# A change to a kernel

A Trainium2 kernel in raw Bass. Each change is traced through the code before it is run; then its result is given, and at the end why.

## The inputs

From the reference program:

~~~python
kernel_name = 'mk_adj_resnorm_d2_adj_r2_572d19'
_drawn_inputs = setup_inputs
def setup_inputs(seed: int=0):
    np.random.seed(seed)
    _w = jnp.asarray
    def _rec_inputs():
        import jax
        import jax.numpy as jnp
        _gk = jax.random.key(seed)
        x = -0.0002928 + 1 * jax.random.normal(jax.random.fold_in(_gk, 1), (8192, 128), jnp.float32)
        _a = jax.random.bernoulli(jax.random.fold_in(_gk, 2), 0.00195312, (8192, 8192))
        _a = jnp.logical_or(_a, jnp.swapaxes(_a, -1, -2))
        _a = jnp.logical_or(_a, jnp.eye(8192, dtype=bool))
        adj = _a.astype(jnp.int32)
        return (x, adj)
    x, adj = _rec_inputs()
    def _L0_gnn_setup():
        import jax, jax.numpy as jnp
        import numpy as np
        N = 8192
        F_IN = 128
        F_OUT = 128
        key = jax.random.key(seed)
        k1, k2, k3 = jax.random.split(key, 3)
        x = jax.random.normal(k1, (N, F_IN), dtype=jnp.float32)
        adj = jax.random.randint(k2, (N, N), 0, 2, dtype=jnp.int32)
        stdv = np.sqrt(6.0 / (2 * F_IN + F_OUT)).astype(np.float32)
        weight = jax.random.uniform(k3, (2 * F_IN, F_OUT), dtype=jnp.float32, minval=-stdv, maxval=stdv)
        bias = jnp.zeros((F_OUT,), dtype=jnp.float32)
        return {'x': x, 'adj': adj, 'weight': weight, 'bias': bias}
    _L0_gnn_all = _L0_gnn_setup()
    _L0_gnn_in = {k: v for k, v in _L0_gnn_all.items() if k in ('weight', 'bias')}
    del _L0_gnn_all
    def _L1_gnn_setup():
        import jax, jax.numpy as jnp
        import numpy as np
        N, IN_DIM, OUT_DIM = (4096, 128, 128)
        key = jax.random.key(seed)
        k1, k2, k3, k4 = jax.random.split(key, 4)
        x = jax.random.normal(k1, (N, IN_DIM), dtype=jnp.float32)
        adj = jax.random.randint(k2, (N, N), 0, 2, dtype=jnp.int32)
        W = jax.random.normal(k3, (OUT_DIM, IN_DIM), dtype=jnp.float32) / np.sqrt(IN_DIM)
        a = jax.random.normal(k4, (2 * OUT_DIM,), dtype=jnp.float32) / np.sqrt(2 * OUT_DIM)
        return {'x': x, 'adj': adj, 'W': W, 'a': a}
    _L1_gnn_all = _L1_gnn_setup()
    _L1_gnn_in = {k: v for k, v in _L1_gnn_all.items() if k in ('W', 'a')}
    del _L1_gnn_all
    return {'x': x, 'adj': adj, 'L0_gnn_weight': _L0_gnn_in['weight'], 'L0_gnn_bias': _L0_gnn_in['bias'], 'L1_gnn_W': _L1_gnn_in['W'], 'L1_gnn_a': _L1_gnn_in['a']}
def setup_inputs(seed=0):
    import zlib
    import numpy as np
    out = dict(_drawn_inputs(seed))
    spreads = {'L0_gnn_bias': (0.0, 0.1)}
    factors = {}
    for name, (base, spread) in spreads.items():
        noise = np.random.default_rng([zlib.crc32(name.encode()), seed]).standard_normal(out[name].shape)
        drawn = base * np.exp(spread * noise) if base else spread * noise
        out[name] = jnp.asarray(drawn.astype(out[name].dtype))
    for name, factor in factors.items():
        out[name] = (out[name] * factor).astype(out[name].dtype)
    return out
~~~

## The kernel

This version passes the check below. Parts that the changes do not touch are left out, as marked.

~~~python
import itertools
import math
from contextlib import ExitStack
import concourse.bass as bass
from concourse import mybir
def bass_two_graph_layers(
    nc: bass.Bass,
    x: bass.AP,
    adj: bass.AP,
    w0: bass.AP,
    b0: bass.AP,
    w1: bass.AP,
    a1: bass.AP,
    out: bass.AP,
):
    fp32, fp16, fp8 = mybir.dt.float32, mybir.dt.float16, mybir.dt.float8e4
    i32, u32 = mybir.dt.int32, mybir.dt.uint32
    ALU, ACT, AX = mybir.AluOpType, mybir.ActivationFunctionType, mybir.AxisListType
    N, F = x.shape
    P = 128
    QUAD = 32
    NQ = P // QUAD
    BYTES = 4
    JQ = N // NQ
    NB = JQ // (QUAD * BYTES)
    NBLK = NB * BYTES
    TILES = N // P
    GROUP = 4
    GROUPS = TILES // GROUP
    TW = NB * P
    SLOTS = 6
    CHECKS = 2
    QUARTERS = 4
    QBLK = NBLK // QUARTERS
    HCOLS = F + 1
    XCOLS = 2 * F + 2
    LO = F + 1
    COUNT = F
    FIRST_INLINE = 3
    EARLY = FIRST_INLINE * GROUP
    CATCH = 12
    CAUGHT = [2, 3, 3]
    CTILES = GROUP * len(CAUGHT)
    CWORDS = P * max(CAUGHT)
    def bands_of(g):
        return g - 1 if g >= FIRST_INLINE else 0
    def done_of(g):
        return bands_of(g) if g >= FIRST_INLINE else CAUGHT[g]
    XSCALE = 4096.0
    X_MAX, X_MIN = 15.0, 2.0 ** -14
    W_SHIFT = 8.0 * math.log(2.0)
    E_ABOVE = 3.0 * math.log(2.0)
    W_CAP = W_SHIFT + E_ABOVE + 0.01
    E_BELOW = 7.0
    W_NORM2 = 7.0
    EPS = 1e-5
    EDGE = [128.0, 128.0, 192.0, 144.0]
    KEPT_BIT = [4, 6, 2, 0]
    KEPT = [1 << bit for bit in KEPT_BIT]
    FOREIGN = 0x8A
    UNPACKED_BIT, UNPACKED = 4, 2.0 ** -5
    BIT_SCALE = [UNPACKED / edge for edge in EDGE]
    PAIRS = GROUPS // 2 - 1
    def every_byte(b):
        return b * 0x01010101
    turns = [(GROUP * 0 + c) for c in range(GROUP)]
    for g in range(1, GROUPS // 2):
        for c in range(GROUP):
            turns += [GROUP * g + c, GROUP * (GROUPS - g) + c]
    turns += [GROUP * (GROUPS // 2) + c for c in range(GROUP)]
    loads = []
    for t in turns:
        if t // GROUP not in loads:
            loads.append(t // GROUP)
    turn_of = {t: u for u, t in enumerate(turns)}
    VERDICT = 8
    order_of = {g: j for j, g in enumerate(loads)}
    def last_turn(j):
        return turn_of[GROUP * loads[j] + GROUP - 1]
    def store_of(g):
        return g // 2 if g < 2 * PAIRS else g - PAIRS
    def stored_bit(g, c):
        return KEPT_BIT[c] + (g % 2 if g < 2 * PAIRS else 0)
    STORES = store_of(GROUPS - 1) + 1
    KEEP_UNTIL = {1: 8, 0: 12}
    store_order = [2, 3, 1, 4, 5, 0, 6, 7, 8]
    stored_at = {n: place for place, n in enumerate(store_order)}
    packed_dram = nc.dram_tensor("packed_adj", (STORES, P, TW), u32, kind="Internal").ap()
    part_dram = nc.dram_tensor("partial_sums", (GROUPS, P, GROUP * HCOLS), fp32, kind="Internal").ap()
    h_dram = nc.dram_tensor("g_h_rows", (N, HCOLS), fp32, kind="Internal").ap()
    x1_dram = nc.dram_tensor("g_x1_rows", (N, F), fp32, kind="Internal").ap()
    e_dram = nc.dram_tensor("g_e_row", (TILES, P), fp32, kind="Internal").ap()
    adj_chunks = adj.rearrange("i (a j) -> (i a) j", a=NQ)
    x_quarters = x.rearrange("(a s b w c) f -> s a w b (c f)", a=NQ, s=QUARTERS, b=NB // QUARTERS, w=QUAD, c=BYTES)
    out_groups = out.rearrange("(a g w c) f -> g a w c f", a=NQ, w=QUAD, c=BYTES)
    adj_tiles = adj.rearrange("(t p) j -> t p j", p=P)
    x_tiles = x.rearrange("(t p) f -> t p f", p=P)
    h_tiles = h_dram.rearrange("(t p) f -> t p f", p=P)
    x1_tiles = x1_dram.rearrange("(t p) f -> t p f", p=P)
    e_tiles = e_dram.rearrange("t (p o) -> t p o", o=1)
    e_row = e_dram.rearrange("(o t) p -> o (t p)", o=1)
    out_tiles = out.rearrange("(t p) f -> t p f", p=P)
    ctx = ExitStack()
    with ctx:
        def sb(name, shape, dt):
            return ctx.enter_context(nc.sbuf_tensor(name, shape, dt))
        def ps(name):
            return ctx.enter_context(nc.psum_tensor(name, [P, 512], fp32))
        def sem(name):
            return ctx.enter_context(nc.semaphore(name))
        adj_in = sb("adj_in", [P, SLOTS, JQ], i32)
        edges = sb("edges", [P, 2, 2, JQ], fp8)
        edgesT = sb("edgesT", [P, 2, TW], u32)
        packed = sb("packed", [P, 2, TW], u32)
        parts0 = sb("parts0", [P, NBLK, XCOLS], fp16)
        parts1 = sb("parts1", [P, NBLK, XCOLS], fp16)
        x_all = sb("x_all", [P, NBLK, F], fp32)
        partial = sb("partial", [P, 2, GROUP, HCOLS], fp32)
        h_row = sb("h_row", [P, 2, GROUP, HCOLS], fp32)
        stray = sb("stray", [P, TW // CHECKS], u32)
        agg_lo = sb("agg_lo", [P, HCOLS], fp32)
        agg = sb("agg", [P, F], fp32)
        part_lo = sb("part_lo", [P, HCOLS], fp32)
        zsum = part_lo
        z = sb("z", [P, 2, F], fp32)
        xT_late = sb("xT_late", [P, GROUP, P], fp32)
        catT = xT_late[:, 0:2, :].rearrange("p c i -> p (c i)")
        x1T = sb("x1T", [P, P], fp32)
        stats = sb("stats", [P, 2, 6], fp32)
        mean_var = sb("mean_var", [P, 2, 2], fp32)
        std = sb("std", [P, 2], fp32)
        rstd = sb("rstd", [P, 2], fp32)
        eps = sb("eps", [P, 1], fp32)
        rcount = sb("rcount", [P, 1], fp32)
        e_all = sb("e_all", [P, TILES], fp32)
        w0_sb = sb("w0_sb", [P, 2, F], fp32)
        w0_self = sb("w0_self", [P, F], fp32)
        w1_sb = sb("w1_sb", [P, F], fp32)
        w1T = sb("w1T", [P, HCOLS], fp32)
        a2_sb = sb("a2_sb", [P, 1], fp32)
        bias = sb("bias", [P, F], fp32)
        ident = sb("ident", [P, P], fp32)
        ones = sb("ones", [1, P], fp32)
        chunk = sb("chunk", [P, 1], u32)
        x_big = sb("x_big", [P, NBLK], fp32)
        gate = sb("gate", [P, 8], fp32)
        okay = sb("okay", [P, 4], fp32)
        top = sb("top", [1, 4], fp32)
        verdict = sb("verdict", [1, 4], fp32)
        flag = sb("flag", [1, 1], i32)
        shift = sb("shift", [P, 1], fp32)
        top_row = sb("top_row", [P, 1], fp32)
        adj_flat = adj_in[:, :, :].rearrange("p s j -> p (s j)")
        packed_in = adj_flat[:, 0:4 * TW].bitcast(u32).rearrange("p (s w) -> p s w", s=4)
        part_in = adj_flat[:, 4 * TW:4 * TW + 5 * GROUP * HCOLS].bitcast(fp32).rearrange("p (s n) -> p s n", s=5)
        y_out = edges[:, :, :, :].rearrange("p h r j -> p (h r j)").bitcast(fp32)\
            .rearrange("p (s c f) -> p s c f", s=4, c=GROUP)
        words_of_turn = [edgesT[:, 0, :], edgesT[:, 1, :], packed[:, 1, :], packed[:, 0, :]]
        def late_blocks(first, last):
            return parts1[:, first:last, :].rearrange("p n f -> p (n f)").bitcast(u32)
        words_of_pair = [late_blocks(48, 64)[:, 0:TW], late_blocks(32, 48)[:, 0:TW]] + [packed[:, 1, :]] * (PAIRS - 2)
        CBLOCK = 20
        late = late_blocks(CBLOCK, 32)
        sizes = [2 * CWORDS, GROUP * HCOLS, HCOLS]
        ends = list(itertools.accumulate(sizes))
        c_words = late[:, 0:ends[0]].rearrange("p (k w) -> p k w", k=2)
        c_part = late[:, ends[0]:ends[1]].bitcast(fp32).rearrange("p (c f) -> p c f", c=GROUP)
        c_lo = late[:, ends[1]:ends[2]].bitcast(fp32)
        g_adj = adj_flat[:, 0:N]
        g_rows = x_all[:, :, :].rearrange("p n f -> p (n f)")
        g_mat = parts1[:, :, :].rearrange("p n f -> p (n f)").bitcast(fp32).rearrange("p (n f) -> p n f", f=HCOLS)
        g_e = parts0[:, :, :].rearrange("p n f -> p (n f)").bitcast(fp32)[:, 0:N]
        g_blockT = edgesT[:, 0, 0:8 * P].bitcast(fp32).rearrange("p (s i) -> p s i", s=2)
        g_x = xT_late[:, 2, :]
        g_x1_row = xT_late[:, 3, :]
        g_h_row = h_row[:, 0, 0, :]
        g_y = y_out[:, 0, 0, :]
        ps_agg = [ps("ps_agg0"), ps("ps_agg1")]
        ps_part = ps("ps_part")
        ps_catT = ps("ps_catT")
        ps_y = ps("ps_y")
        ps_x1T = ps("ps_x1T")
        ps_h = ps("ps_h")
        ps_small = ps("ps_small")
        sums = [ps_agg[0], ps_agg[1], ps_part, ps_y]
        ps_caught = ps_small
        xT = partial[:, :, :, :].rearrange("p s c f -> p (s c f)")[:, 0:2 * GROUP * P]\
            .rearrange("p (s c i) -> p s c i", s=2, c=GROUP)
        ps_xT = [ps_catT, ps_x1T]
        ps_u = [ps_y, ps_h]
        ps_v = [ps_part, ps_agg[1]]
        ps_xT_late, ps_v_late = ps_catT, ps_y
        g_banks = [ps_agg[1], ps_small]
        s_xfirst = sem("x_first_words_landed")
        s_x = [sem(f"x_landed{s}") for s in range(QUARTERS)]
        s_xp = [sem(f"x_lower_landed{s}") for s in range(QUARTERS)]
        s_const = sem("w0_landed")
        s_bias = sem("bias_landed")
        s_const1 = sem("w1_and_a_landed")
        s_fill = sem("constants_filled")
        s_id = sem("ident_cleared")
        s_w1T = sem("w1T_done")
        s_w1Tc = sem("w1T_copied")
        s_hi0 = sem("u_hi_made")
        s_lo0 = sem("u_lo_made")
        s_xbig = sem("u_extremes_made")
        s_norm = sem("w_norm_made")
        s_adj = [sem(f"adj_landed{s}") for s in range(SLOTS)]
        s_chunk = sem("chunk_numbers_made")
        s_conv = sem("quarter_converted")
        s_tr = sem("quarter_transposed")
        s_check = sem("checked")
        s_pack = sem("tile_packed")
        s_joined = sem("pair_joined")
        s_pkst = sem("packed_stored")
        s_agg = sem("agg_summed")
        s_rdeg = sem("rdegree_made")
        s_aglo = sem("agg_lo_scaled")
        s_part = sem("partial_summed")
        s_partlo = sem("partial_lo_scaled")
        s_partk = sem("partial_made")
        s_partst = sem("partial_stored")
        s_self = sem("w0_self_made")
        s_xT = sem("xT_done")
        s_xTc = [sem("even_xT_copied"), sem("odd_xT_copied")]
        s_u = sem("u_done")
        s_v = sem("v_done")
        s_vkept = sem("v_kept")
        s_xTl = sem("late_xT_done")
        s_xTlc = sem("late_xT_copied")
        s_z = sem("z_made")
        s_bn = sem("bn_made")
        s_stats = sem("stats_made")
        s_std = sem("std_made")
        s_rstd = sem("rstd_made")
        s_x1 = sem("x1_made")
        s_x1T = sem("x1T_done")
        s_x1Tc = sem("x1T_copied")
        s_h = sem("h_done")
        s_hc = sem("h_copied")
        s_max0 = sem("max_made")
        s_max0T = sem("max_transposed")
        s_top0 = sem("band0_max_made")
        s_neg = sem("shift_made")
        s_bc = sem("shift_broadcast")
        s_shift = sem("shift_copied")
        s_e = sem("e_kept")
        s_exponent = sem("exponents_made")
        s_w = sem("weights_made")
        s_wh = sem("weighted_made")
        s_hi1 = sem("weighted_hi_made")
        s_lo1 = sem("weighted_lo_made")
        s_gate = sem("gates_made")
        s_redT = sem("gates_transposed")
        s_top = sem("extremes_made")
        s_vord = sem("verdict_steps")
        s_flag = sem("flag_made")
        s_cunp = sem("caught_words_unpacked")
        s_csum = sem("caught_summed")
        s_clo = sem("caught_lo_copied")
        s_ckept = sem("caught_kept")
        s_cst = sem("caught_stored")
        s_pkld = [sem(f"packed_landed{s}") for s in range(5)]
        s_partld = [sem(f"partial_landed{s}") for s in range(5)]
        s_unp = sem("unpacked")
        s_sum1 = sem("sum1_done")
        s_padd = sem("partial_added")
        s_sum1r = sem("sum1_read")
        s_rden = sem("rdenominator_made")
        s_z1 = sem("z1_made")
        s_bn1 = sem("bn1_made")
        s_st1 = sem("stats1_made")
        s_std1 = sem("std1_made")
        s_rstd1 = sem("rstd1_made")
        s_out = sem("out_made")
        s_outst = [sem(f"out_stored{s}") for s in range(4)]
        s_outl = sem("last_rows_stored")
        g_landed = sem("g_adj_landed")
        g_matl = sem("g_matrix_landed")
        g_ones = sem("g_ones_filled")
        g_made = sem("g_rows_made")
        g_masked = sem("g_exponents_masked")
        g_exp = sem("g_exp_made")
        g_T = sem("g_blocks_transposed")
        g_Tc = sem("g_blocks_copied")
        g_used = sem("g_blocks_used")
        g_agg = sem("g_agg_made")
        g_xrow = sem("g_x_row_landed")
        g_catT = sem("g_catT_done")
        g_catTc = sem("g_catT_copied")
        g_ysum = sem("g_y_done")
        g_stats = sem("g_stats_made")
        g_std = sem("g_std_made")
        g_x1 = sem("g_x1_made")
        g_x1T = sem("g_x1T_done")
        g_x1Tc = sem("g_x1T_copied")
        g_h = sem("g_h_done")
        g_hc = sem("g_h_copied")
        g_hst = sem("g_rows_stored")
        g_out = sem("g_out_made")
        g_outst = sem("g_out_stored")
        g_chain = [sem(f"g_vector_steps{layer}") for layer in range(2)]
        block = ctx.enter_context(nc.Block())
        def wait(eng, semaphore, count):
            if not isinstance(count, int) or count > 0:
                eng.wait_ge(semaphore, count)
        def wait_apart(eng, *waits):
            waits = [(semaphore, count if isinstance(count, int) else eng.to_reg(count)) for semaphore, count in waits]
            eng.wait_ge(s_fill, 1)
            for semaphore, count in waits:
                wait(eng, semaphore, count)
        def on(t, lag):
            return 0 <= t - lag < TILES
        def catching(t):
            return 0 <= t - CATCH < CTILES
        def inline(t):
            return EARLY <= t < TILES
        FIRST_AFTER = [4, 6, 8, 10, 12, 14]
        WARM = [6, 8]
        AHEAD = 2
        def late_group(t):
            return t + 1 if AHEAD <= t + 1 < GROUPS else None
        def contract(eng, bank, words, moving, blocks, first, last):
            rows = words.bitcast(fp8).rearrange("p (b i c) -> p b c i", i=P, c=BYTES)
            cols = moving.shape[2]
            for n in blocks:
                done = eng.matmul(bank[:, 0:cols], rows[:, n // BYTES, n % BYTES, :], moving[:, n, :],
                                  start=(n == first), stop=(n == last))
            return done
        def general_loop(eng, step):
            for layer in range(2):
                step(layer, 0)
                with eng.Fori(1, TILES) as t:
                    step(layer, t)
        def g_before(eng, layer, t):
            if layer == 0:
                wait(eng, g_hc, t)
            elif isinstance(t, int):
                eng.wait_ge(g_hc, TILES)
            else:
                eng.wait_ge(g_out, t)
        def exponents_at(g):
            return GROUP * g + 7 if g > 0 else 9
        def weighted_at(g):
            return exponents_at(g) + 1
        ALL_STORED = [16 * NQ * sum(1 for j in range(GROUPS - 1) if j % 4 == s) for s in range(4)]
        def load_first_words(eng, a):
            eng.dma_start(x_all[QUAD * a:QUAD * (a + 1), 0:BYTES, :].rearrange("p c f -> p (c f)"),
                          x_quarters[0, a][:, 0, :]).then_inc(s_xfirst, 16)
        def load_x(eng, s, a, landed):
            first = 1 if s == 0 else 0
            eng.dma_start(x_all[QUAD * a:QUAD * (a + 1), QBLK * s + BYTES * first:QBLK * (s + 1), :]
                          .rearrange("p (b c) f -> p b (c f)", c=BYTES), x_quarters[s, a][:, first:, :])\
                .then_inc(landed, 16)
        def store_last_rows(eng, a):
            j = GROUPS - 1
            eng.dma_start(out_groups[loads[j], a, :, GROUP - 1, :],
                          y_out[QUAD * a:QUAD * (a + 1), j % 4, GROUP - 1, :]).then_inc(s_outl, 16)
        @block.sync
        def _(sp):
# ... lines 361 to 377 left out
            def store_partial(g):
                sp.wait_ge(s_partk, GROUP * (g + 1) - EARLY)
                wait(sp, s_partst, 16 * (g - FIRST_INLINE))
                sp.dma_start(part_dram[g], partial[:, g % 2, :, :].rearrange("p c f -> p (c f)")).then_inc(s_partst, 16)
            def store_caught(k):
                sp.wait_ge(s_ckept, GROUP * (k + 1))
                sp.dma_start(part_dram[k], c_part[:, :, :].rearrange("p c f -> p (c f)")).then_inc(s_cst, 16)
# ... lines 385 to 409 left out
            def store_rows(j):
                sp.wait_ge(s_out, last_turn(j) + 1)
                for a in range(NQ):
                    sp.dma_start(out_groups[loads[j], a], y_out[QUAD * a:QUAD * (a + 1), j % 4, :, :])\
                        .then_inc(s_outst[j % 4], 16)
# ... lines 415 to 444 left out
            with sp.Else():
                def step(layer, t):
                    g_before(sp, layer, t)
                    if isinstance(t, int) and layer == 0:
                        sp.wait_ge(s_sum1, TILES)
                        sp.dma_start(g_mat[:, :, 0:F], x.rearrange("(n p) f -> p n f", p=P)).then_inc(g_matl, 16)
                    if isinstance(t, int) and layer == 1:
                        sp.wait_ge(g_hst, 48 * TILES)
                        sp.dma_start(g_mat[:, :, 0:F], h_dram[:, 0:F].rearrange("(n p) f -> p n f", p=P))\
                            .then_inc(g_matl, 16)
                        sp.dma_start(g_e, e_row.to_broadcast([P, N])).then_inc(g_matl, 16)
# ... lines 456 to 459 left out
        def _(act):
# ... lines 461 to 468 left out
            def copy_late_xT(j):
                act.wait_ge(s_xTl, j - AHEAD + 1)
                wait(act, s_v, j)
                act.activation(xT_late[:, :, :].rearrange("p c i -> p (c i)"), ps_xT_late[:, :], ACT.Copy)\
                    .then_inc(s_xTlc, 1)
            def copy_even_xT(j):
                act.wait_ge(s_xT, j + 1)
                wait(act, s_u, j - 1)
                if j == 2:
                    act.wait_ge(s_v, 1)
                act.activation(xT[:, 0, :, :].rearrange("p c i -> p (c i)"), ps_xT[0][:, :], ACT.Copy)\
                    .then_inc(s_xTc[0], 1)
            def split_u(j):
                act.wait_ge(s_u, j + 1)
                act.activation(parts0[:, GROUP * j:GROUP * (j + 1), 0:F],
                               ps_u[j % 2][:, :].rearrange("p (c f) -> p c f", c=GROUP), ACT.Copy, scale=XSCALE)\
                    .then_inc(s_hi0, 1)
            def convert(t, r):
                m = NQ * t + r
                act.wait_ge(s_adj[m % SLOTS], 16 * (m // SLOTS + 1))
                wait(act, s_tr, m - NQ + 1)
                act.activation(edges[:, r // 2, r % 2, :], adj_in[:, m % SLOTS, :], ACT.Copy,
                               scale=EDGE[t % GROUP], saturate=False).then_inc(s_conv, 1)
            def copy_x1T(t):
                act.wait_ge(s_x1T, t + 1)
                wait(act, s_h, t)
                act.activation(x1T[:, :], ps_x1T[:, 0:P], ACT.Copy).then_inc(s_x1Tc, 1)
            def copy_h(t):
                act.wait_ge(s_h, t + 1)
                wait(act, s_lo1, t // GROUP - 1)
                act.activation(h_row[:, t // GROUP % 2, t % GROUP, :], ps_h[:, 0:HCOLS], ACT.Copy).then_inc(s_hc, 1)
            def deviation(t):
                act.wait_ge(s_stats, t + 1)
                wait(act, s_rstd, t)
                act.activation(std[:, 0:1], mean_var[:, 0, 1:2], ACT.Sqrt, bias=eps[:, :]).then_inc(s_std, 1)
            def weights(g):
                e = h_row[:, g % 2, :, F]
                act.wait_ge(s_exponent, g + 1)
                act.activation(e, e, ACT.Exp).then_inc(s_w, 1)
            def weighted_hi(g):
# ... lines 509 to 511 left out
                for n in KEEP_UNTIL:
                    if g == KEEP_UNTIL[n]:
                        act.wait_ge(s_pkst, 16 * (stored_at[n] + 1))
                act.activation(parts1[:, GROUP * g:GROUP * (g + 1), 0:HCOLS], h_row[:, g % 2, :, :], ACT.Copy)\
                    .then_inc(s_hi1, 1)
            for j in range(GROUPS + 1):
# ... lines 518 to 525 left out
            for t in range(TILES + 3):
                if on(t + 1, 0) and t > 0:
                    convert(t + 1, 0)
                    convert(t + 1, 1)
                if late_group(t) is not None:
                    copy_late_xT(late_group(t))
                if on(t, 3):
                    copy_x1T(t - 3)
                for g in range(GROUPS - 1):
                    if t == weighted_at(g):
                        weighted_hi(g)
                if on(t, 1):
                    deviation(t - 1)
                for g in range(GROUPS - 1):
                    if t == exponents_at(g):
                        weights(g)
                if on(t + 1, 0):
                    convert(t + 1, 2)
                    convert(t + 1, 3)
                if on(t, 3):
                    copy_h(t - 3)
            weights(GROUPS - 1)
            weighted_hi(GROUPS - 1)
            for u in range(TILES):
                act.wait_ge(s_st1, u + 1)
                wait(act, s_rstd1, u - 1)
                act.activation(std[:, u % 2:u % 2 + 1], mean_var[:, u % 2, 1:2], ACT.Sqrt, bias=eps[:, :])\
                    .then_inc(s_std1, 1)
            act.wait_ge(s_out, TILES)
            store_last_rows(act, 2)
            store_last_rows(act, 3)
            act.wait_ge(s_flag, 1)
            general = act.value_load(flag[0:1, 0:1], min_val=0, max_val=1)
            with act.If(general == 0):
                pass
            with act.Else():
                def step(layer, t):
                    u = TILES * layer + t
                    if layer == 1:
                        act.wait_ge(g_masked, t + 1)
                        act.activation(g_rows, g_rows, ACT.Exp, bias=shift[:, :]).then_inc(g_exp, 1)
                    for c in range(NBLK // 4):
                        act.wait_ge(g_T, NBLK // 4 * u + c + 1)
                        wait(act, g_used, NBLK // 4 * u + c - 1)
                        act.activation(g_blockT[:, c % 2, :], g_banks[c % 2][:, :], ACT.Copy).then_inc(g_Tc, 1)
                    if layer == 0:
                        act.wait_ge(g_catT, t + 1)
                        act.activation(catT[:, :], ps_catT[:, 0:2 * P], ACT.Copy).then_inc(g_catTc, 1)
                    act.wait_ge(g_stats, u + 1)
                    act.activation(std[:, 0:1], mean_var[:, 0, 1:2], ACT.Sqrt, bias=eps[:, :]).then_inc(g_std, 1)
                    if layer == 0:
                        act.wait_ge(g_x1T, t + 1)
                        act.activation(x1T[:, :], ps_x1T[:, 0:P], ACT.Copy).then_inc(g_x1Tc, 1)
                        act.wait_ge(g_h, t + 1)
                        wait(act, g_hst, 48 * t)
                        act.activation(g_h_row, ps_h[:, 0:HCOLS], ACT.Copy).then_inc(g_hc, 1)
                general_loop(act, step)
        @block.tensor
        def _(pe):
            def transpose_x(j):
                if j == 0:
                    pe.wait_ge(s_xfirst, 16 * NQ)
                elif j < QUARTERS:
                    pe.wait_ge(s_x[0], 16 * NQ)
                else:
                    pe.wait_ge(s_x[j // QUARTERS], 16 * 2)
                    pe.wait_ge(s_xp[j // QUARTERS], 16 * 2)
                wait(pe, s_xTc[j % 2], j // 2)
                for c in range(GROUP):
                    last = pe.transpose(ps_xT[j % 2][:, c * P:(c + 1) * P], x_all[:, GROUP * j + c, :], ident[:, :])
                last.then_inc(s_xT, 1)
            def dense(j):
                pe.wait_ge(s_xTc[j % 2], j // 2 + 1)
                wait(pe, s_lo0, j - 1)
                for c in range(GROUP):
                    last = pe.matmul(ps_u[j % 2][:, c * F:(c + 1) * F], xT[:, j % 2, c, :], w0_sb[:, 0, :],
                                     start=True, stop=True)
                last.then_inc(s_u, 1)
            def dense_self(j):
                if j == 0:
                    pe.wait_ge(s_self, 1)
                for c in range(GROUP):
                    last = pe.matmul(ps_v[j][:, c * F:(c + 1) * F], xT[:, j, c, :], w0_self[:, :],
                                     start=True, stop=True)
                last.then_inc(s_v, 1)
            def late_transpose_x(j):
                wait(pe, s_xTlc, j - AHEAD)
                for c in range(GROUP):
                    last = pe.transpose(ps_xT_late[:, c * P:(c + 1) * P], x_all[:, GROUP * j + c, :], ident[:, :])
                last.then_inc(s_xTl, 1)
            def late_dense_self(j):
                pe.wait_ge(s_xTlc, j - AHEAD + 1)
                pe.wait_ge(s_vkept, j)
                for c in range(GROUP):
                    last = pe.matmul(ps_v_late[:, c * F:(c + 1) * F], xT_late[:, c, :], w0_self[:, :],
                                     start=True, stop=True)
                last.then_inc(s_v, 1)
            pe.wait_ge(s_fill, 1)
            for j in range(GROUPS + 1):
                for _ in range(WARM[j] if j < len(WARM) else 0):
                    pe.transpose(ps_small[:, 0:P], ident[:, :], ident[:, :])
                if j < GROUPS:
                    transpose_x(j)
                if j == 1:
                    pe.wait_ge(s_const, 16)
                if j > 0:
                    dense(j - 1)
                if 0 < j <= AHEAD:
                    dense_self(j - 1)
            pe.wait_ge(s_const1, 16 * 2)
            pe.transpose(ps_small[:, 0:P], w1_sb[:, :], ident[:, :])
            pe.matmul(ps_small[:, F:F + 1], w1_sb[:, :], a2_sb[:, :], start=True, stop=True).then_inc(s_w1T, 1)
            def first_layer(t):
                pe.wait_ge(s_tr, NQ * (t + 1))
                wait(pe, s_z, t - 1)
                if t == 0:
                    pe.wait_ge(s_lo0, GROUPS)
                if t == 1:
                    pe.wait_ge(s_vkept, AHEAD)
                contract(pe, ps_agg[t % 2], edgesT[:, t % 2, :], parts0[:, :, 0:2 * F + 1],
                         range(NBLK), 0, NBLK - 1).then_inc(s_agg, 1)
            def transpose_x1(t):
                pe.wait_ge(s_x1, t + 1)
                wait(pe, s_x1Tc, t)
                pe.transpose(ps_x1T[:, 0:P], x_all[:, t, :], ident[:, :]).then_inc(s_x1T, 1)
            def hidden(t):
                if t == 0:
                    pe.wait_ge(s_w1Tc, 1)
                pe.wait_ge(s_x1Tc, t + 1)
                wait(pe, s_hc, t)
                pe.matmul(ps_h[:, 0:HCOLS], x1T[:, :], w1T[:, 0:HCOLS], start=True, stop=True).then_inc(s_h, 1)
            def second_layer_inline(t):
                bands = bands_of(t // GROUP)
                pe.wait_ge(s_lo1, bands)
                wait(pe, s_partk, t - EARLY)
                contract(pe, ps_part, edgesT[:, t % 2, :], parts1, range(0, bands * GROUP), 0, bands * GROUP - 1)\
                    .then_inc(s_part, 1)
            def caught(i):
                blocks = GROUP * CAUGHT[i // GROUP]
                if i == 0:
                    pe.wait_ge(s_shift, 1)
                pe.wait_ge(s_cunp, i + 1)
                wait(pe, s_ckept, i)
                contract(pe, ps_caught, c_words[:, i % 2, :], parts1, range(blocks), 0, blocks - 1).then_inc(s_csum, 1)
            def second_layer(u, blocks):
                first = GROUP * done_of(turns[u] // GROUP)
                last = contract(pe, sums[u % 4], words_of_turn[u % 4], parts1, blocks, first, NBLK - 1)
                if blocks[-1] == NBLK - 1:
                    last.then_inc(s_sum1, 1)
            for t in range(TILES):
                if on(t, 3):
                    transpose_x1(t - 3)
                if late_group(t) is not None:
                    late_transpose_x(late_group(t))
                first_layer(t)
                if on(t, 3):
                    hidden(t - 3)
                if late_group(t) is not None:
                    late_dense_self(late_group(t))
                if inline(t):
                    second_layer_inline(t)
                if catching(t):
                    caught(t - CATCH)
                if t == 7:
                    pe.wait_ge(s_max0, 1)
                    pe.transpose(ps_small[0:1, 0:P], gate[:, 7:8], ident[:, :]).then_inc(s_max0T, 1)
                if t == 8:
                    pe.wait_ge(s_neg, 1)
                    pe.matmul(ps_small[:, 0:1], ones[0:1, :], verdict[0:1, 2:3], start=True, stop=True)\
                        .then_inc(s_bc, 1)
            FIRST = GROUP * done_of(0)
            READY = GROUP * (GROUPS - 2)
            pe.wait_ge(s_lo1, GROUPS - 2)
            pe.wait_ge(s_unp, 1)
            pe.wait_ge(s_z, TILES - 1)
            transpose_x1(TILES - 3)
            second_layer(0, range(FIRST, FIRST + 8))
            hidden(TILES - 3)
            transpose_x1(TILES - 2)
            second_layer(0, range(FIRST + 8, FIRST + 16))
            hidden(TILES - 2)
            transpose_x1(TILES - 1)
            second_layer(0, range(FIRST + 16, FIRST + 24))
            hidden(TILES - 1)
            second_layer(0, range(FIRST + 24, READY))
            pe.wait_ge(s_unp, 2)
            pe.wait_ge(s_z, TILES)
            second_layer(1, range(FIRST, READY))
            pe.wait_ge(s_unp, 3)
            pe.wait_ge(s_partk, TILES - EARLY)
            second_layer(2, range(FIRST, READY))
            pe.wait_ge(s_lo1, GROUPS - 1)
            for u in range(3):
                second_layer(u, range(READY, READY + GROUP))
            pe.wait_ge(s_lo1, GROUPS)
            for u in range(3):
                second_layer(u, range(READY + GROUP, NBLK))
            for u in range(3, TILES):
                pe.wait_ge(s_unp, u + 1)
                wait(pe, s_sum1r, u - 3)
                second_layer(u, range(GROUP * done_of(turns[u] // GROUP), NBLK))
                if u == VERDICT:
                    pe.wait_ge(s_gate, 1)
                    for c in range(3):
                        last = pe.transpose(ps_small[0:1, c * P:(c + 1) * P], gate[:, c:c + 1], ident[:, :])
                    last.then_inc(s_redT, 1)
            pe.wait_ge(s_flag, 1)
            general = pe.value_load(flag[0:1, 0:1], min_val=0, max_val=1)
            with pe.If(general == 0):
                pass
            with pe.Else():
                pe.wait_ge(s_sum1r, TILES)
                def step(layer, t):
                    u = TILES * layer + t
                    pe.wait_ge(g_made, u + 1)
                    if isinstance(t, int):
                        pe.wait_ge(g_matl, 16 * (1 + 2 * layer))
                        pe.wait_ge(g_ones, 1)
                    def blocks_product(c):
                        pe.wait_ge(g_Tc, NBLK // 4 * u + c + 1)
                        for b in range(4):
                            n = 4 * c + b
                            last = pe.matmul(ps_agg[0][:, 0:HCOLS], g_blockT[:, c % 2, b * P:(b + 1) * P],
                                             g_mat[:, n, :], start=(n == 0), stop=(n == NBLK - 1))
                        last.then_inc(g_used, 1)
                    for c in range(NBLK // 4):
                        wait(pe, g_Tc, NBLK // 4 * u + c - 1)
                        for b in range(4):
                            n = 4 * c + b
                            last = pe.transpose(g_banks[c % 2][:, b * P:(b + 1) * P], g_rows[:, n * P:(n + 1) * P],
                                                ident[:, :])
                        last.then_inc(g_T, 1)
                        if c > 0:
                            blocks_product(c - 1)
                    blocks_product(NBLK // 4 - 1)
                    if layer == 0:
                        pe.wait_ge(g_agg, t + 1)
                        pe.wait_ge(g_xrow, 16 * (t + 1))
                        pe.transpose(ps_catT[:, 0:P], agg[:, :], ident[:, :])
                        pe.transpose(ps_catT[:, P:2 * P], g_x, ident[:, :]).then_inc(g_catT, 1)
                        pe.wait_ge(g_catTc, t + 1)
                        pe.matmul(ps_y[:, 0:F], catT[:, 0:P], w0_sb[:, 0, :], start=True, stop=False)
                        pe.matmul(ps_y[:, 0:F], catT[:, P:2 * P], w0_sb[:, 1, :],
                                  start=False, stop=True).then_inc(g_ysum, 1)
                        pe.wait_ge(g_x1, t + 1)
                        pe.transpose(ps_x1T[:, 0:P], g_x1_row, ident[:, :]).then_inc(g_x1T, 1)
                        pe.wait_ge(g_x1Tc, t + 1)
                        pe.matmul(ps_h[:, 0:HCOLS], x1T[:, :], w1T[:, 0:HCOLS], start=True, stop=True)\
                            .then_inc(g_h, 1)
                general_loop(pe, step)
        @block.vector
        def _(dve):
            dve.memset(stray[:, :], 0)
            dve.wait_ge(s_fill, 1)
            dve.wait_ge(s_const, 16)
            dve.tensor_tensor(w0_self[:, :], w0_sb[:, 1, :], ident[:, :], ALU.add).then_inc(s_self, 1)
            def copy_odd_xT(j):
                dve.wait_ge(s_xT, j + 1)
                wait(dve, s_u, j - 1)
                if j == 3:
                    dve.wait_ge(s_v, 2)
                dve.tensor_copy(xT[:, 1, :, :].rearrange("p c i -> p (c i)"), ps_xT[1][:, :]).then_inc(s_xTc[1], 1)
            def split_u_lo(j):
                blk = slice(GROUP * j, GROUP * (j + 1))
                dve.wait_ge(s_hi0, j + 1)
                dve.scalar_tensor_tensor(parts0[:, blk, LO:LO + F],
                                         ps_u[j % 2][:, :].rearrange("p (c f) -> p c f", c=GROUP), XSCALE,
                                         parts0[:, blk, 0:F], ALU.mult, ALU.subtract).then_inc(s_lo0, 1)
            def keep_v(j):
                dve.wait_ge(s_v, j + 1)
                if j == 0:
                    dve.wait_ge(s_bias, 16)
                dve.tensor_tensor(x_all[:, GROUP * j:GROUP * (j + 1), :],
                                  (ps_v[j] if j < AHEAD else ps_v_late)[:, :].rearrange("p (c f) -> p c f", c=GROUP),
                                  bias[:, :].rearrange("p (o f) -> p o f", o=1).to_broadcast([P, GROUP, F]),
                                  ALU.add).then_inc(s_vkept, 1)
            def w_norm():
                dve.wait_ge(s_const1, 16 * 2)
                dve.tensor_tensor(z[:, 0, :], w1_sb[:, :], w1_sb[:, :], ALU.mult).then_inc(s_norm, 1)
                dve.wait_ge(s_norm, 1)
                dve.tensor_reduce(gate[:, 6:7], z[:, 0, :], AX.X, ALU.add).then_inc(s_norm, 1)
            def transpose(t, r):
                dve.wait_ge(s_conv, NQ * t + r + 1)
                wait(dve, s_agg, t - 1)
                if inline(t - 2):
                    dve.wait_ge(s_part, t - 2 - EARLY + 1)
                src = edges[:, r // 2, r % 2, :].bitcast(u32).rearrange("p (b w) -> p b w", b=NB)
                dst = edgesT[:, t % 2, :].rearrange("p (b r i) -> p r b i", b=NB, r=NQ)
                dve.transpose(dst[:, r], src).then_inc(s_tr, 1)
            def pack(t):
                g, c = t // GROUP, t % GROUP
                dve.wait_ge(s_tr, NQ * (t + 1))
                bits, word = edgesT[:, t % 2, :], packed[:, g % 2, :]
                if c == 0:
                    if g % 2 == 0 or g // 2 - 1 in KEEP_UNTIL:
# ... lines 821 to 829 left out
            def check(g, part):
                width = TW // CHECKS
                dve.wait_ge(s_pack, GROUP * (g + 1))
                wait(dve, s_check, CHECKS * g + part)
                dve.scalar_tensor_tensor(stray[:, :], packed[:, g % 2, part * width:(part + 1) * width],
                                         every_byte(FOREIGN), stray[:, :],
                                         ALU.bitwise_and, ALU.bitwise_or).then_inc(s_check, 1)
            def join(p):
                words = slice(bands_of(2 * p) * P, TW)
                dve.wait_ge(s_pack, 2 * GROUP * (p + 1))
                dve.wait_ge(s_check, 2 * CHECKS * (p + 1))
                dve.scalar_tensor_tensor(words_of_pair[p][:, words], packed[:, 1, words], 1, packed[:, 0, words],
                                         ALU.logical_shift_left, ALU.bitwise_or).then_inc(s_joined, 1)
            def degree(t):
                dve.wait_ge(s_agg, t + 1)
                wait(dve, s_z, t)
                dve.reciprocal(rcount[:, :], ps_agg[t % 2][:, COUNT:COUNT + 1]).then_inc(s_rdeg, 1)
            def residual_lo(t):
                dve.wait_ge(s_rdeg, t + 1)
                if t % GROUP == 0:
                    dve.wait_ge(s_vkept, t // GROUP + 1)
                dve.scalar_tensor_tensor(agg_lo[:, 0:F], ps_agg[t % 2][:, LO:LO + F], rcount[:, :], x_all[:, t, :],
                                         ALU.mult, ALU.add).then_inc(s_aglo, 1)
            def residual(t):
                dve.wait_ge(s_aglo, t + 1)
                if t == 0:
                    dve.wait_ge(s_norm, 2)
                wait(dve, s_x1, t - 1)
                dve.scalar_tensor_tensor(z[:, t % 2, :], ps_agg[t % 2][:, 0:F], rcount[:, :], agg_lo[:, 0:F],
                                         ALU.mult, ALU.add).then_inc(s_z, 1)
            def moments(t):
                dve.wait_ge(s_z, t + 1)
                dve.bn_stats(stats[:, 0, :], z[:, t % 2, :]).then_inc(s_bn, 1)
            def moments_joined(t):
                wait_apart(dve, (s_bn, t + 1))
                dve.bn_aggr(mean_var[:, 0, :], stats[:, 0, :]).then_inc(s_stats, 1)
            def normed(t):
                dve.wait_ge(s_std, t + 1)
                dve.reciprocal(rstd[:, 0:1], std[:, 0:1]).then_inc(s_rstd, 1)
                dve.wait_ge(s_rstd, t + 1)
                dve.tensor_scalar(x_all[:, t, :], z[:, t % 2, :], mean_var[:, 0, 0:1], rstd[:, 0:1],
                                  ALU.subtract, ALU.mult).then_inc(s_x1, 1)
            def keep_partial(t):
                g, c = t // GROUP, t % GROUP
                dve.wait_ge(s_part, t - EARLY + 1)
                wait(dve, s_partk, t - EARLY)
                dve.tensor_scalar(part_lo[:, :], ps_part[:, LO:LO + HCOLS], BIT_SCALE[c], None, ALU.mult)\
                    .then_inc(s_partlo, 1)
                dve.wait_ge(s_partlo, t - EARLY + 1)
                if c == 0:
                    wait(dve, s_partst, 16 * (g - FIRST_INLINE - 1))
                dve.scalar_tensor_tensor(partial[:, g % 2, c, :], ps_part[:, 0:HCOLS], BIT_SCALE[c], part_lo[:, :],
                                         ALU.mult, ALU.add).then_inc(s_partk, 1)
            def exponents(g):
                e = h_row[:, g % 2, :, F]
                dve.wait_ge(s_hc, GROUP * (g + 1))
                dve.wait_ge(s_shift, 1)
                dve.tensor_copy(e_all[:, GROUP * g:GROUP * (g + 1)], e).then_inc(s_e, 1)
                dve.wait_ge(s_e, g + 1)
                dve.tensor_scalar(e, e, shift[:, :], W_CAP, ALU.add, ALU.min).then_inc(s_exponent, 1)
            def weighted(g):
                rows = h_row[:, g % 2, :, 0:F]
                dve.wait_ge(s_w, g + 1)
                dve.tensor_tensor(rows, rows, h_row[:, g % 2, :, F:F + 1].to_broadcast([P, GROUP, F]), ALU.mult)\
                    .then_inc(s_wh, 1)
            def weighted_lo(g):
                blk = slice(GROUP * g, GROUP * (g + 1))
                dve.wait_ge(s_hi1, g + 1)
                dve.tensor_tensor(parts1[:, blk, LO:LO + HCOLS], h_row[:, g % 2, :, :], parts1[:, blk, 0:HCOLS],
                                  ALU.subtract).then_inc(s_lo1, 1)
            def first_max():
                dve.wait_ge(s_hc, GROUP)
                dve.tensor_reduce(gate[:, 7:8], h_row[:, 0, :, F], AX.X, ALU.max).then_inc(s_max0, 1)
            def first_shift():
                dve.wait_ge(s_max0T, 1)
                dve.tensor_reduce(top[0:1, 3:4], ps_small[0:1, 0:P], AX.X, ALU.max).then_inc(s_top0, 1)
                dve.wait_ge(s_top0, 1)
                dve.tensor_scalar(verdict[0:1, 2:3], top[0:1, 3:4], -1.0, W_SHIFT, ALU.mult, ALU.add)\
                    .then_inc(s_neg, 1)
            def keep_shift():
                dve.wait_ge(s_bc, 1)
                dve.tensor_copy(shift[:, :], ps_small[:, 0:1]).then_inc(s_shift, 1)
            def extremes(s):
                blk = slice(QBLK * s, QBLK * (s + 1))
                dve.tensor_reduce(x_big[:, blk], parts0[:, blk, 0:F], AX.X, ALU.max, apply_absolute_value=True)\
                    .then_inc(s_xbig, 1)
# ... lines 916 to 971 left out
            def one_tile(words, source, g, c):
                up, mask = UNPACKED_BIT - stored_bit(g, c), every_byte(1 << UNPACKED_BIT)
                if up == 0:
                    return dve.tensor_single_scalar(words, source, mask, ALU.bitwise_and)
                return dve.tensor_scalar(words, source, abs(up), mask,
                                         ALU.logical_shift_left if up > 0 else ALU.logical_shift_right, ALU.bitwise_and)
            def unpack_caught(i):
                k, c = i // GROUP, i % GROUP
                words = slice(0, P * CAUGHT[k])
                if c == 0:
                    dve.wait_ge(s_joined, store_of(k) + 1)
                wait(dve, s_csum, i - 1)
                one_tile(c_words[:, i % 2, words], words_of_pair[store_of(k)][:, words], k, c).then_inc(s_cunp, 1)
            def keep_caught(i):
                dve.wait_ge(s_csum, i + 1)
                wait(dve, s_ckept, i)
                if i % GROUP == 0:
                    wait(dve, s_cst, 16 * (i // GROUP))
                dve.tensor_copy(c_lo[:, :], ps_caught[:, LO:LO + HCOLS]).then_inc(s_clo, 1)
                dve.wait_ge(s_clo, i + 1)
                dve.tensor_tensor(c_part[:, i % GROUP, :], ps_caught[:, 0:HCOLS], c_lo[:, :], ALU.add)\
                    .then_inc(s_ckept, 1)
            def unpack(u):
# ... lines 995 to 1016 left out
                else:
                    dve.wait_ge(s_sum1, u - 3)
                one_tile(words_of_turn[u % 4][:, words], source[:, words], g, c).then_inc(s_unp, 1)
            def sum_rows(u):
                t = turns[u]
                g, c = t // GROUP, t % GROUP
                bank = sums[u % 4]
                wait(dve, s_z1, u)
                s = part_slot(order_of[g])
                if c == 0:
                    dve.wait_ge(s_partld[s], 16 * partials_in_slot(order_of[g]))
                dve.wait_ge(s_sum1, u + 1)
                dve.tensor_tensor(zsum[:, :], bank[:, LO:LO + HCOLS], part_in[:, s, c * HCOLS:(c + 1) * HCOLS],
                                  ALU.add).then_inc(s_padd, 1)
                dve.wait_ge(s_padd, u + 1)
                dve.tensor_tensor(zsum[:, :], bank[:, 0:HCOLS], zsum[:, :], ALU.add).then_inc(s_sum1r, 1)
            def denominator(u):
                dve.wait_ge(s_sum1r, u + 1)
                dve.reciprocal(rcount[:, :], zsum[:, COUNT:COUNT + 1]).then_inc(s_rden, 1)
            def attended(u):
                dve.wait_ge(s_rden, u + 1)
                wait(dve, s_out, u - 1)
                dve.scalar_tensor_tensor(z[:, u % 2, :], zsum[:, 0:F], rcount[:, :], x_all[:, turns[u], :],
                                         ALU.mult, ALU.add).then_inc(s_z1, 1)
            def moments1(u):
                dve.wait_ge(s_z1, u + 1)
                dve.bn_stats(stats[:, u % 2, :], z[:, u % 2, :]).then_inc(s_bn1, 1)
            def moments1_joined(u):
                wait_apart(dve, (s_bn1, u + 1))
                dve.bn_aggr(mean_var[:, u % 2, :], stats[:, u % 2, :]).then_inc(s_st1, 1)
            def scale1(u):
                s = u % 2
                dve.wait_ge(s_std1, u + 1)
                dve.reciprocal(rstd[:, s:s + 1], std[:, s:s + 1]).then_inc(s_rstd1, 1)
# ... lines 1051 to 1058 left out
            def part_slot(j):
                return (j - 1) % 4 if j > 0 else 4
            def partials_in_slot(j):
                return sum(1 for i in range(j + 1) if part_slot(i) == part_slot(j))
# ... lines 1063 to 1135 left out
            with dve.Else():
                dve.wait_ge(s_out, TILES)
                def step(layer, t):
# ... lines 1139 to 1141 left out
                    def link(ins):
                        n[0] += 1
                        ins.then_inc(g_chain[layer], 1)
                        wait_apart(dve, (g_chain[layer], steps * t + n[0]))
# ... lines 1146 to 1149 left out
                    else:
# ... lines 1151 to 1157 left out
                        dve.scalar_tensor_tensor(g_rows, g_adj, 0.0, g_rows, ALU.not_equal, ALU.mult)\
                            .then_inc(g_made, 1)
                    dve.wait_ge(g_used, NBLK // 4 * (u + 1))
                    dve.wait_ge(g_xrow, 16 * (u + 1))
                    link(dve.reciprocal(rcount[:, :], ps_agg[0][:, COUNT:COUNT + 1]))
                    if layer == 0:
                        dve.tensor_scalar(agg[:, :], ps_agg[0][:, 0:F], rcount[:, :], None, ALU.mult)\
                            .then_inc(g_agg, 1)
                        dve.wait_ge(g_ysum, t + 1)
# ... lines 1167 to 1186 left out
        def _(pool):
# ... lines 1188 to 1201 left out
            def load(t, r):
                m = NQ * t + r
                first_row = JQ * r + P * (t // GROUP) + t % GROUP
                wait(pool, s_conv, m - SLOTS + 1)
                pool.indirect_dma_start(adj_in[:, m % SLOTS, :], None, adj_chunks,
                                        bass.IndirectOffsetOnAxis(chunk[:, 0:1], 0),
                                        element_offset=first_row * N).then_inc(s_adj[m % SLOTS], 16)
# ... lines 1209 to 1215 left out
            with pool.Else():
                pool.wait_ge(s_sum1, TILES)
                pool.memset(g_mat[:, :, F:F + 1], 1.0).then_inc(g_ones, 1)
                def step(layer, t):
                    if layer == 0:
# ... lines 1221 to 1229 left out
_INS = ['x', 'adj', 'L0_gnn_weight', 'L0_gnn_bias', 'L1_gnn_W', 'L1_gnn_a']
def kernel(**inputs):
# ... lines 1232 to 1237 left out
    for name in _INS:
        a = _np.ascontiguousarray(inputs[name])
        arrays[f"in_{name}_dram"] = a
        args.append(nc.dram_tensor(f"in_{name}_dram", a.shape, _mybir.dt.from_np(a.dtype), kind="ExternalInput").ap())
    out_shape = inputs['x'].shape
    args.append(nc.dram_tensor("out_0_dram", out_shape, _mybir.dt.float32, kind="ExternalOutput").ap())
# ... lines 1244 to 1247 left out
~~~

## The check

Each version is built for the chip and then run in the instruction-level simulator with its race detector on. The run must end, and the outputs must be finite and agree with the reference within bounds. A version can fail by a data race, a semaphore race, a deadlock, NaN or inf, wrong values, a read of memory that it has not written, or a refusal by the build. The simulator fills memory that was never written with NaN and refuses most reads of bytes that still belong to an earlier tile.

## Change 1, to the kernel above

~~~diff
--- before.py
+++ after.py
@@ -33,7 +33,7 @@
     QUARTERS = 4
     QBLK = NBLK // QUARTERS
     HCOLS = F + 1
-    XCOLS = 2 * F + 2
+    XCOLS = 2 * F + 8
     LO = F + 1
     COUNT = F
     FIRST_INLINE = 3
@@ -119,10 +119,10 @@
         h_row = sb("h_row", [P, 2, GROUP, HCOLS], fp32)
         stray = sb("stray", [P, TW // CHECKS], u32)
         agg_lo = sb("agg_lo", [P, HCOLS], fp32)
-        agg = sb("agg", [P, F], fp32)
         part_lo = sb("part_lo", [P, HCOLS], fp32)
         zsum = part_lo
         z = sb("z", [P, 2, F], fp32)
+        agg = z[:, 1, :]
         xT_late = sb("xT_late", [P, GROUP, P], fp32)
         catT = xT_late[:, 0:2, :].rearrange("p c i -> p (c i)")
         x1T = sb("x1T", [P, P], fp32)
@@ -168,7 +168,8 @@
         c_lo = late[:, ends[1]:ends[2]].bitcast(fp32)
         g_adj = adj_flat[:, 0:N]
         g_rows = x_all[:, :, :].rearrange("p n f -> p (n f)")
-        g_mat = parts1[:, :, :].rearrange("p n f -> p (n f)").bitcast(fp32).rearrange("p (n f) -> p n f", f=HCOLS)
+        g_mat = parts1[:, :, :].rearrange("p n f -> p (n f)").bitcast(fp32)[:, 0:NBLK * HCOLS]\
+            .rearrange("p (n f) -> p n f", f=HCOLS)
         g_e = parts0[:, :, :].rearrange("p n f -> p (n f)").bitcast(fp32)[:, 0:N]
         g_blockT = edgesT[:, 0, 0:8 * P].bitcast(fp32).rearrange("p (s i) -> p s i", s=2)
         g_x = xT_late[:, 2, :]
~~~

### Trace

1. The diff, hunk by hunk.
   - `XCOLS` goes from 258 to 264. `parts0` and `parts1` become [128, 64, 264] fp16, and the block pitch under every view flattened from them changes.
   - `agg` stops being a tensor of its own and becomes `z[:, 1, :]`. It is used only in the general branch.
   - `g_mat` is cut to the first `NBLK * HCOLS` fp32 words before it is reshaped.

2. Space. The large tensors, in bytes per partition:
   - `adj_in` 49152, `edges` 8192, `edgesT` and `packed` 16384 each
   - `parts0` and `parts1` 33792 each, `x_all` 32768
   - `partial` and `h_row` 4128 each, `stray` 4096

   These make 202816. Next come `agg_lo` and `part_lo` 1032, `z` 1024, `xT_late` 2048, `x1T` 512 and the statistics and small vectors 88, giving 207520. Then `e_all` 256, `w0_sb` 1024, `w0_self` 512, `w1_sb` 512, `w1T` 516, `a2_sb` 4, and `bias`, `ident` and `ones` 1536, giving 211880. The rest, from `chunk` to `top_row`, is 352, giving 212232. The Trainium skill's page "SBUF — State Buffer" puts the usable size near 208 KiB, which is 212992. Rounding each tensor up to 32 bytes adds about 408, giving 212640. It fits, narrowly.

3. The views over `parts1`. `late_blocks(48, 64)` holds 16 * 132 = 2112 words and `[:, 0:TW]` takes 2048. `late_blocks(20, 32)` holds 1584 words and `ends` is 768, 1284, 1413. The last word falls in block 30, as it did at the old pitch (1413 / 129 = 10.95, now 10.7). Block boundaries, and so the `KEEP_UNTIL` groups 8 and 12, still fall at blocks 32 and 48. These close.

4. `g_mat`: 64 * 264 / 2 = 8448 fp32 words, cut to 64 * 129 = 8256, reshapes evenly. `g_e` takes 8192 of 8448. Both close.

5. Does the `agg` alias collide? Vector writes it in the Else branch after `dve.wait_ge(s_out, TILES)`, when the main path's `z` rows are finished. Some general step lines are left out, so which half of `z` they use in layer 0 cannot be settled. The branch runs only for a nonzero flag, and the lines that make the flag are left out too.

6. First layer. `contract(pe, ps_agg[t % 2], ..., parts0[:, :, 0:2 * F + 1], ...)` names 257 columns explicitly. At t = 0, 1 and 63 the added columns 258..263 of `parts0` are not read. This closes.

7. Second layer. `contract` takes `cols = moving.shape[2]` and streams `moving[:, n, :]`. The three callers pass `parts1` whole, so `cols` is now 264. The output is 264 * 4 = 1056 bytes, inside a 2 KiB bank, so the shape is legal.

8. Who writes columns 258..263 of `parts1`? `weighted_hi` writes `parts1[:, GROUP * g:GROUP * (g + 1), 0:HCOLS]`, columns 0..128. `weighted_lo` writes `parts1[:, blk, LO:LO + HCOLS]`, columns 129..257. Together they cover 0..257. At the old width that was the whole row, and now six columns remain.

9. Could the overlays have filled them? `words_of_pair[0]` and `[1]` lie in blocks 32..63, and `c_words`, `c_part` and `c_lo` in blocks 20..30. Blocks 0..19 carry no overlay. `g_mat` is written only in the general branch, after `s_sum1`. The left-out setup lines are not visible, but no printed line fills these columns.

10. First trip. At t = 12, `inline(12)` holds and `bands_of(3)` is 2. Tensor waits `s_lo1 >= 2` and reads `parts1[:, 0..7, 0:264]`. `s_lo1` vouches only for columns 129..257 of groups 0 and 1, and through `s_hi1` for 0..128. Columns 258..263 of block 0 are read unwritten. `caught(0)`, in the same trip, reads the same blocks. At t = 40 bands are 9 and blocks 0..35 are read. At turn 63 `done_of(8)` is 7, so blocks 28..63 are read. The fault recurs in every trip.

11. Does the NaN spread? Each moving column makes its own output column, so it lands in bank columns 258..263. `keep_partial`, `keep_caught` and `sum_rows` stop at column 257. The result values would stay right, but the check itself refuses the read of unwritten memory.

12. Weighing. Space, overlays, `g_mat` and bank width close. The `agg` alias is only an open possibility in the general branch. The read in step 10 occurs on every schedule, at t = 12, before any final output is stored. The forecast is a read of never-written memory in `second_layer_inline`. What could overturn it is an unseen fill of the whole of `parts1`.

Verdict before the run: it reads memory that it has not written, or goes out of bounds (chance of passing: 9 in 100).

### Result

The version read memory that it had not written, or went out of bounds.

~~~text
RuntimeError: Attempt to read data for sbuf tensor parts1 (id: 11) accessed memory that's partially uninitialized
~~~

## Trying a fix

Step 10 found this fault. The message names `parts1`, partially uninitialized, which fits columns 258..263, left out by `weighted_hi` and `weighted_lo` at `XCOLS = 2 * F + 8`. All three second-layer callers pass `parts1` whole, so each must stream only the `2 * HCOLS` written columns, as `first_layer` already slices its own.

~~~diff
--- before.py
+++ after.py
@@ -660,5 +660,6 @@
                 pe.wait_ge(s_lo1, bands)
                 wait(pe, s_partk, t - EARLY)
-                contract(pe, ps_part, edgesT[:, t % 2, :], parts1, range(0, bands * GROUP), 0, bands * GROUP - 1)\
+                contract(pe, ps_part, edgesT[:, t % 2, :], parts1[:, :, 0:2 * HCOLS],
+                         range(0, bands * GROUP), 0, bands * GROUP - 1)\
                     .then_inc(s_part, 1)
             def caught(i):
@@ -668,8 +669,10 @@
                 pe.wait_ge(s_cunp, i + 1)
                 wait(pe, s_ckept, i)
-                contract(pe, ps_caught, c_words[:, i % 2, :], parts1, range(blocks), 0, blocks - 1).then_inc(s_csum, 1)
+                contract(pe, ps_caught, c_words[:, i % 2, :], parts1[:, :, 0:2 * HCOLS],
+                         range(blocks), 0, blocks - 1).then_inc(s_csum, 1)
             def second_layer(u, blocks):
                 first = GROUP * done_of(turns[u] // GROUP)
-                last = contract(pe, sums[u % 4], words_of_turn[u % 4], parts1, blocks, first, NBLK - 1)
+                last = contract(pe, sums[u % 4], words_of_turn[u % 4], parts1[:, :, 0:2 * HCOLS],
+                                blocks, first, NBLK - 1)
                 if blocks[-1] == NBLK - 1:
                     last.then_inc(s_sum1, 1)
~~~

Each contraction now streams columns 0..257, exactly those that `weighted_hi` and `weighted_lo` write, and the row padding is not streamed. The product width returns to 258, and no allocation or semaphore count changes. The build evidently accepted the wider tensors, since the failure was a read. What remains is a left-out reader of whole rows, or a clash of the `agg` alias in the general branch, which likely does not run on these inputs. Chance of passing: 91 in 100.

The patched version passed the check.

The run confirms that streaming 258 columns in all three contractions removes the refused read; the patched version was not run on a chip. The patch cures the fault and gives up nothing: the 264-column rows, the `agg` alias and the cut of `g_mat` stay, and no wait is added. The three hunks were tested only together. That the general branch likely does not run rests on left-out lines and is not shown.

## Why change 1 failed

The rule comes from the message, here for the moving operand of a matmul: its read of a tensor may not touch bytes that were never written. `contract` takes its width from `moving.shape[2]`, so where a tensor is passed whole, the width of the allocation decides what is read. In the kernel before the change, rows of 258 columns made the two weighted writes cover the whole row, and passing `parts1` whole was sound.

On a chip only the checker's objection would remain. `lhsT.T @ rhs` makes one output column from each moving column, so the padding lands in bank columns 258..263, inside the 2 KiB bank. `keep_partial`, `keep_caught` and `sum_rows` stop at column 257. A chip run was not run.

The trace in hindsight. The forecast before the first run was right. Step 8 decided it, by setting the written columns 0..257 against the 264 streamed in step 7, and step 10 placed the first read; these steps hold. The message names the tensor but not the instruction, so that placing rests on the code. The last sentence of step 9 is false: `join` writes 2048 words through each of `words_of_pair[0]` and `words_of_pair[1]`, and at 132 words a block these fill columns 258..263 of blocks 48..62 and 32..46. No printed line ahead of the general branch fills these columns in blocks 0..19, so the first read in step 10 is not affected. The result settles the space doubt of step 2, since the version was built and ran, and the doubt of step 12 about an unseen fill of the whole of `parts1`. Step 5 rested on left-out lines. Its `agg = z[:, 1, :]` alias is also in the patched version, and whether the general branch ran there is not shown, so that doubt stays open.

To carry over. When a row of a buffer is widened for padding, find each reader that takes its width from the shape, such as `moving.shape[2]`, and compare it with the columns the writers name.
